# A change to a kernel

A Trainium2 kernel in raw Bass. Each change is traced through the code before it is run; then its result is given, and at the end why.

## The inputs

From the reference program:

~~~python
kernel_name = 'mk_recurrent_d2_jaxref_r8_2f5461'
~~~

The reference program's inputs, by name, type and shape:

~~~text
L0_attn_hidden_states: float32 [1, 2048, 128]
L0_attn_norm_weight: float32 [128]
L0_attn_Lambda_re: float32 [32]
L0_attn_Lambda_im: float32 [32]
L0_attn_log_step: float32 [32]
L0_attn_B_re: float32 [32, 128]
L0_attn_B_im: float32 [32, 128]
L0_attn_C_re: float32 [128, 32]
L0_attn_C_im: float32 [128, 32]
L0_attn_D: float32 [128]
L0_ffn_w_gate: float32 [352, 128]
L0_ffn_w_up: float32 [352, 128]
L0_ffn_w_down: float32 [128, 352]
L1_attn_w_attn: float32 [128, 384]
L1_attn_b_attn: float32 [384]
L1_attn_w_proj: float32 [128, 128]
L1_attn_b_proj: float32 [128]
L1_ffn_Wg: float32 [128, 8]
L1_ffn_bg: float32 [8]
L1_ffn_W1: float32 [8, 128, 512]
L1_ffn_b1: float32 [8, 512]
L1_ffn_W2: float32 [8, 512, 128]
L1_ffn_b2: float32 [8, 128]
~~~

## The kernel

This version passes the check below. Parts that the changes do not touch are left out, as marked.

~~~python
from contextlib import ExitStack
import numpy as np
import concourse.bass as bass
from concourse import mybir
F32 = mybir.dt.float32
BF16 = mybir.dt.bfloat16
I32 = mybir.dt.int32
U32 = mybir.dt.uint32
ALU = mybir.AluOpType
ACT = mybir.ActivationFunctionType
X = mybir.AxisListType.X
P = 128
L = 2048
D = 128
T = L // P
G = 4
TG = T // G
GN = L // G
S = 32
I = 352
# ... lines 21 to 24 left out
H = 16
DH = 8
HQ = 4
V1 = DH + 1
SCALE = DH ** -0.5
NP = 3
KR = 96
RM = NP * NP * DH
E = 8
F = 512
NS = T + E - 1
# ... lines 36 to 45 left out
def build(nc, a, out):
    ctx = ExitStack()
    with ctx:
        def sb(name, shape, dt=F32):
            return ctx.enter_context(nc.sbuf_tensor(name, shape, dt))
        def sem(name):
            return ctx.enter_context(nc.semaphore(name))
        def dram(name, shape, dt):
            return nc.dram_tensor(name, shape, dt).ap()
        qk_scratch = dram("qk_scratch", [2, G, NP, P, GN], BF16)
        negmax_scratch = dram("negmax_scratch", [G * HQ, NP * HQ, GN], BF16)
# ... lines 57 to 60 left out
        ident, mask_q, mask_k, zsum, lower, ones = (consts[:, i, :] for i in range(6))
        misc_c = consts[:, 6, :]
# ... lines 63 to 66 left out
        tmp = sb("tmp", [P, T, D])
        xt = sb("xt", [P, L])
# ... lines 69 to 95 left out
        pt = sb("pt", [P, 2, L])
        qv, qm = pt[:, 0, :], pt[:, 1, :]
        prob = pt[:, :, :].rearrange("p a (b n) -> p (a b) n", n=GN)
        watt = sb("watt", [P, 3 * D])
        wqk = sb("wqk", [P, 2, D])
        wproj = sb("wproj", [P, D])
        batt = sb("batt", [P, 2])
        bvp = sb("bvp", [P, 2, P])
        wg_bg = sb("wg_bg", [P, 2, E])
# ... lines 105 to 112 left out
        v9 = sb("v9", [P, T, H, V1])
        qf, ot, oot = wz, zz, w2
        oo = rho[:, :].rearrange("p (t d) -> p t d", d=D)
        qp = xqt[:, 0:NP * GN].bitcast(BF16).rearrange("p (k c n) -> p k c n", k=2, c=NP)
        pmax = sb("pmax", [P, 2, HQ * TG, G])
        nmax = sb("nmax", [P, 3, HQ * TG])
        nparts = sb("nparts", [P, TG, NP, HQ], BF16)
# ... lines 120 to 126 stand in the diff
        slot = sb("slot", [P, T], U32)
        eid = sb("eid", [P, NS])
        widx = sb("widx", [P, 2, NS], U32)
        w1, w2e, hid = (mlp_mem[:, 2 * F * i:2 * F * (i + 1)].rearrange("p (b n) -> p b n", b=2) for i in range(3))
# ... lines 131 to 136 stand in the diff
        var_ready = sem("var_ready"); std_ready = sem("std_ready")
        u_ready = sem("u_ready"); xq_ready = sem("xq_ready"); wq_ready = sem("wq_ready")
        angle_ready = sem("angle_ready"); sin_ready = sem("sin_ready"); bc_ready = sem("bc_ready")
        dt_ready = sem("dt_ready"); lamdt_ready = sem("lamdt_ready")
        pe_tr = sem("pe_tr"); tr_copied = sem("tr_copied")
        wtr = sem("wtr"); wtr_copied = sem("wtr_copied")
        gu_done = sem("gu_done"); sg_ready = sem("sg_ready"); h_ready = sem("h_ready")
        hscale_ready = sem("hscale_ready"); hv_ready = sem("hv_ready"); hround_ready = sem("hround_ready")
        hq_ready = sem("hq_ready"); hq_tr = sem("hq_tr"); hqt_ready = sem("hqt_ready")
        down_done = sem("down_done"); g0_ready = sem("g0_ready")
        ssm_pe = sem("ssm_pe"); ssm_dve = sem("ssm_dve")
# ... lines 148 to 165 stand in the diff
        ew_in = [sem(f"ew_in{i}") for i in range(2)]
        xs_in = [sem(f"xs_in{i}") for i in range(2)]
        z_ready = sem("z_ready"); xs_tr = sem("xs_tr"); xst_ready = sem("xst_ready"); hid_done = sem("hid_done"); hid_ready = sem("hid_ready")
        y_done = sem("y_done"); ys_ready = sem("ys_ready")
        ys_stored = [sem(f"ys_stored{i}") for i in range(2)]
        y_gathered = sem("y_gathered"); gate_in = sem("gate_in"); g1_ready = sem("g1_ready")
        out_ready = sem("out_ready"); out_stored = sem("out_stored")
# ... lines 173 to 179 stand in the diff
        def sets_before(u):
            return sum(TG * (g + 1) for g, _ in units[:u])
# ... lines 182 to 212 stand in the diff
                sp.dma_start(x[:, TG * i:TG * i + TG, :], x_dram[:, TG * i:TG * i + TG, :]).then_inc(x_in[i], 16)
            sp.dma_start(wgu[:, 0:NW // 2, :], a["L0_ffn_w_gate"].rearrange("(c r) d -> r c d", r=RW)).then_inc(w0_in, 16)
            sp.dma_start(wgu[:, NW // 2:NW, :], a["L0_ffn_w_up"].rearrange("(c r) d -> r c d", r=RW)).then_inc(w0_in, 16)
            sp.dma_start(wd[:, :], a["L0_ffn_w_down"]).then_inc(w0_in, 16)
            for r, (one, two) in enumerate((("re", "im"), ("im", "re"), ("im", "re"), ("re", "im"))):
                rows = slice(S * r, S * r + S)
                for c, name in enumerate(("Lambda_re", "Lambda_im", "log_step")):
                    sp.dma_start(par[rows, c:c + 1], a[f"L0_attn_{name}"].rearrange("(s o) -> s o", o=1)).then_inc(w0_in, 16)
# ... lines 221 to 234 left out
            sp.dma_start(wg_bg[:, 1, :], row("L1_ffn_bg").broadcast_to([P, E])).then_inc(w1_in, 16)
            sp.dma_start(bvp[:, 0, :], row("L1_attn_b_attn", 2 * D, 3 * D).broadcast_to([P, P])).then_inc(w1_in, 16)
            sp.dma_start(bvp[:, 1, :], row("L1_attn_b_proj").broadcast_to([P, P])).then_inc(w1_in, 16)
            sp.dma_start(qa[RM + NP:KR, :, :], a["pad_rows"][NP:, 0:H * GN].rearrange("c (h n) -> c h n", h=H)).then_inc(pads_in, 16)
            sp.wait_ge(zero_ready, 1)
            for j in range(NS):
                sp.dma_start(moe_in[j * P:(j + 1) * P, :], zero[:, :]).then_inc(moe_zeroed, 16)
            def load_q(u):
# ... lines 243 to 248 stand in the diff
                                 src.unsqueeze(0).broadcast_to([NP, DH, HQ, GN])).then_inc(qa_loaded[q], 16)
                sp.dma_start(qa[RM:RM + NP, HQ * q:HQ * q + HQ, :],
                             a["pad_rows"][NP:2 * NP, 0:HQ * GN].rearrange("c (h t) -> c h t", h=HQ)).then_inc(qa_loaded[q], 16)
            def negmax(u):
                g, q = units[u]
                sp.wait_ge(nmt_ready, u + 1)
# ... lines 255 to 281 stand in the diff
            sp.wait_ge(out_stored, 16 * G)
        @block.gpsimd
        def _(pool):
            steps = [0]
            def link(ins):
                steps[0] += 1
                ins.then_inc(pool_step, 1)
                pool.wait_ge(pool_step, steps[0])
# ... lines 290 to 323 left out
            for k in range(2):
                pool.tensor_copy(wqk[:, k, :].rearrange("p (d h) -> p d h", h=H),
                                 watt[:, k * D:(k + 1) * D].rearrange("p (h d) -> p d h", d=DH)).then_inc(wqk_ready, 1)
            pool.wait_ge(slot_ready, 1)
            pool.wait_ge(moe_zeroed, 16 * NS)
            for t in range(T):
                pool.indirect_dma_start(out=moe_in, out_offset=bass.IndirectOffsetOnAxis(ap=slot[:, t:t + 1], axis=0),
                                        in_=xn[:, t, :], in_offset=None).then_inc(moe_scattered, 16)
# ... lines 332 to 337 stand in the diff
                    pool.wait_ge(y_done, j - 1)
                    pool.wait_ge(ys_ready, j - 1)
                row = bass.IndirectOffsetOnAxis(ap=widx[:, 0, j:j + 1], axis=0)
                exp = bass.IndirectOffsetOnAxis(ap=widx[:, 1, j:j + 1], axis=0)
# ... lines 342 to 356 left out
        def _(dve):
            steps = [0]
            def link(ins):
                steps[0] += 1
                ins.then_inc(dve_step, 1)
                dve.wait_ge(dve_step, steps[0])
# ... lines 363 to 509 left out
            for t in range(T):
# ... lines 511 to 533 left out
                elif k == 2:
# ... lines 535 to 537 left out
                    dve.tensor_tensor(ug, ug, bank[5][:, :], ALU.add).then_inc(ssm_dve, 1)
                elif g >= 1:
                    residual(g - 1)
                if t >= 1:
                    round_h(t - 1)
            round_h(T - 1)
            residual(G - 1)
# ... lines 545 to 621 stand in the diff
                taken[0] += 1
                dve.wait_ge(s_done, n + 1)
                w = min(GN, (units[u][0] * TG + i + 1) * P - cc * GN)
                dve.tensor_reduce(pmax[:, u % 2, j * TG + i, cc:cc + 1], bank[n % 2][:, 0:w], X, ALU.max).then_inc(max_taken, 1)
            def max_parts(u):
                dve.wait_ge(max_taken, taken[0])
                neg, r = nmax[:, 0, :], nmax[:, 1, :]
                link(dve.tensor_reduce(neg, pmax[:, u % 2, :, 0:units[u][0] + 1], X, ALU.max, negate=True))
                if u >= 1:
                    dve.wait_ge(nparts_tr, u)
                pt3 = [nparts[:, :, cc, :].rearrange("p t h -> p h t") for cc in range(NP)]
                n3, r3 = (y.rearrange("p (h t) -> p h t", t=TG) for y in (neg, r))
                link(dve.tensor_copy(pt3[0], n3))
                link(dve.tensor_tensor(r3, n3, pt3[0], ALU.subtract))
                link(dve.tensor_copy(pt3[1], r3))
                dve.tensor_tensor(pt3[2], r3, pt3[1], ALU.subtract).then_inc(nparts_ready, 1)
# ... lines 638 to 642 left out
            def normalise(u):
# ... lines 644 to 650 left out
                for i in range(TG):
                    dst = oo[:, i, q * HQ * DH:(q + 1) * HQ * DH].rearrange("p (h d) -> p h d", d=DH)
# ... lines 653 to 664 left out
            def expert_out(j):
# ... lines 666 to 670 left out
                dve.scalar_tensor_tensor(out=ys[:, b, :], in0=bank[7][:, 0:D], scalar=0.5, in1=b2e[:, b, :],
                                         op0=ALU.mult, op1=ALU.add).then_inc(ys_ready, 1)
            for u in range(2):
                for step in max_steps(u):
                    take_max(*step)
                max_parts(u)
            for s, (u, kt) in enumerate(sets):
                if kt == 1 and u >= 1:
                    copy_out(u - 1)
                steps_here = maxima[s]
                for step in steps_here[:2]:
                    take_max(*step)
                kind, n = (jobs[s - 1] if s >= 1 else None) or (None, 0)
                if kind == "out":
# ... lines 685 to 698 stand in the diff
                dve.wait_ge(g1_ready, g + 1)
                dve.wait_ge(s1_ready, g + 1)
                link(dve.scalar_tensor_tensor(out=flat(tmp), in0=flat(xn), scalar=1.0, in1=flat(tmp), op0=ALU.add, op1=ALU.mult))
                link(dve.tensor_tensor(flat(tmp), flat(tmp), flat(up), ALU.mult))
                dve.scalar_tensor_tensor(out=flat(x), in0=flat(tmp), scalar=0.5, in1=flat(x), op0=ALU.mult, op1=ALU.add).then_inc(out_ready, 1)
            copy_out(NU - 1)
            normalise(NU - 1)
# ... lines 706 to 710 left out
        def _(act):
# ... lines 712 to 781 left out
            def copy_xt(g):
                act.wait_ge(xn2_tr, TG * (g + 1))
                act.copy(xt[:, g * GN:(g + 1) * GN], bank[g][:, :]).then_inc(xt2_ready, 1)
            for g in range(G):
                for t in range(g * TG, (g + 1) * TG):
                    act.activation(xn[:, t, :], x[:, t, :], ACT.Identity, scale=st[:, 4, t:t + 1],
                                   bias=st[:, 11, t:t + 1]).then_inc(xn_ready, 1)
# ... lines 789 to 796 stand in the diff
                    act.wait_ge(nmt_stored[u % 2], 16 * (u // 2))
                act.copy(nmt[:, u % 2, :], bank[7][0:NP * HQ, 0:GN // 2].bitcast(BF16)).then_inc(nmt_ready, 1)
            def copy_heads(g):
# ... lines 800 to 823 left out
            def store_out(j):
                act.wait_ge(ys_ready, j + 1)
                act.dma_start(moe_out[j * P:(j + 1) * P, :], ys[:, j % 2, :]).then_inc(ys_stored[j % 2], 16)
            max_rows(0)
            n = 0
            for s, (u, kt) in enumerate(sets):
# ... lines 830 to 834 left out
                for j in range(HQ):
                    act.wait_ge(st_done, n + 1)
                    if n >= 8:
                        act.wait_ge(pv_done, (n - 8) // HQ + 1)
                    act.activation(prob[:, n % 8, off:GN], bank[2 + j][:, off:GN], ACT.Exp).then_inc(p_ready, 1)
                    n += 1
                    if j == 1 and s >= 1 and jobs[s - 1]:
                        kind, k = jobs[s - 1]
                        if kind == "max":
# ... lines 844 to 855 stand in the diff
                act.activation(xn[:, tl, :], tmp[:, tl, :], ACT.Tanh, scale=0.5).then_inc(g1_ready, 1)
                if g == 0:
                    copy_heads(G - 1)
        @block.tensor
        def _(pe):
# ... lines 861 to 879 left out
            def hidden_tr(t):
# ... lines 881 to 884 left out
                for cc, (k0, w) in enumerate(KC):
                    ins = pe.transpose(bank[4][0:w, cc * P:(cc + 1) * P], hq[:, b, k0:k0 + w], ident)
                ins.then_inc(hq_tr, 1)
            def down(t):
# ... lines 889 to 892 left out
                for cc, (_, w) in enumerate(KC):
                    ins = pe.matmul(bank[6 + g % 2][:, (t % TG) * P:(t % TG + 1) * P], hqt[0:w, b, cc, :], wdt[0:w, cc, :],
                                    start=(cc == 0), stop=(cc == 2))
                ins.then_inc(down_done, 1)
            def ssm(t):
# ... lines 898 to 905 left out
                elif k == 2:
                    pe.wait_ge(ssm_dve, 4 * g + 3)
                    for i in range(TG):
                        ins = pe.matmul(bank[5][:, i * P:(i + 1) * P], w2[:, i * P:(i + 1) * P], ct[:, :], start=True, stop=True)
                    ins.then_inc(ssm_pe, 1)
            for t in range(T):
# ... lines 912 to 915 left out
                for k in range(2):
                    ins = pe.matmul(bank[2 * b + k][:, 0:I], xqt[:, t * P:(t + 1) * P], wt[:, k * I:(k + 1) * I], start=True, stop=True)
# ... lines 918 to 930 left out
            pe.wait_ge(wqk_ready, 2)
            pe.wait_ge(z0_read, G)
            def norm_tr(g):
# ... lines 934 to 963 stand in the diff
                g, q = units[u]
                n, h = n_max[0], HQ * q + j
                n_max[0] += 1
                w = min(GN, (g * TG + i + 1) * P - cc * GN)
                pe.wait_ge(ka_loaded[cc], 16 * NP)
                pe.wait_ge(qa_loaded[q], 16 * (NP + 1) * (g + 1))
# ... lines 970 to 972 left out
                ins = pe.matmul(bank[n % 2][:, 0:w], qa[0:KR, h, i * P:(i + 1) * P], ka[0:KR, h, cc * GN:cc * GN + w],
                                start=True, stop=not diag)
                if diag:
                    ins = pe.matmul(bank[n % 2][:, w - P:w], identb[:, :], maskb[:, 0, :], start=False, stop=True)
                ins.then_inc(s_done, 1)
            def key_scores(s, j):
                u, kt = sets[s]
# ... lines 980 to 986 stand in the diff
                ins = pe.matmul(bank[2 + j][:, off:GN], ka[0:KR, h, kt * P:(kt + 1) * P], qa[0:KR, h, off:GN],
                                start=True, stop=not diag)
                if diag:
                    ins = pe.matmul(bank[2 + j][:, off:off + P], identb[:, :], maskb[:, 1, :], start=False, stop=True)
                ins.then_inc(st_done, 1)
            def values(s):
                u, kt = sets[s]
                g, q = units[u]
# ... lines 995 to 1000 stand in the diff
                                    start=(kt == 0), stop=(kt == TG * (g + 1) - 1), skip_group_check=True)
                ins.then_inc(pv_done, 1)
            def bank7_read(kind, n):
                if kind == "max":
                    pe.wait_ge(nmt_ready, n + 1)
                elif kind == "out":
                    pe.wait_ge(o_ready, TG * (n + 1))
                elif kind == "heads":
# ... lines 1009 to 1019 stand in the diff
                tiles = [slice(i * P, (i + 1) * P) for i in range(TG)]
                if kind == "max":
                    pe.wait_ge(nparts_ready, n + 1)
                    for i in range(TG):
                        ins = pe.transpose(bank[7][0:NP * HQ, i * P // 2:(i + 1) * P // 2].bitcast(BF16),
                                           nparts[:, i, :, :].rearrange("p c h -> p (c h)"), identb[:, :])
                    ins.then_inc(nparts_tr, 1)
                elif kind == "out":
                    pe.wait_ge(o_copied, n + 1)
                    for tl in tiles:
                        ins = pe.transpose(bank[7][:, tl], ot[:, tl], ident)
                    ins.then_inc(o_tr, 1)
                elif kind == "heads":
                    pe.wait_ge(o_ready, TG * QG * (n + 1))
                    for i, tl in enumerate(tiles):
                        ins = pe.transpose(bank[7][:, tl], oo[:, i, :], ident)
                    ins.then_inc(oo_tr, 1)
                elif kind == "project":
                    pe.wait_ge(oot_ready, n + 1)
# ... lines 1039 to 1055 stand in the diff
                    ins.then_inc(y_done, 1)
            for step in max_steps(0):
                max_scores(*step)
            job("max", 0)
            last = ("max", 0)
# ... lines 1061 to 1077 stand in the diff
                job(*one)
                last = one
_NAMES = ["L0_attn_hidden_states", "L0_attn_norm_weight", "L0_attn_Lambda_re", "L0_attn_Lambda_im",
# ... lines 1081 to 1127 left out
~~~

## The check

Each version is built for the chip and then run in the instruction-level simulator with its race detector on. The run must end, and the outputs must be finite and agree with the reference within bounds. A version can fail by a data race, a semaphore race, a deadlock, NaN or inf, wrong values, a read of memory that it has not written, or a refusal by the build. The simulator fills memory that was never written with NaN and refuses most reads of bytes that still belong to an earlier tile.

## Change 1, to the kernel above

~~~diff
--- before.py
+++ after.py
@@ -120,7 +120,7 @@
         th, zb = xt[:, 0:F], xt[:, F:2 * F]
         nmt = sb("nmt", [NP * HQ, 2, GN], BF16)
         oden = sb("oden", [P, TG * HQ])
-        lg = pt[:, 0, 0:8 * T * E].rearrange("p (i n) -> p i n", i=8)
+        lg = tmp[:, 0:8, :]
         lsmall = sb("lsmall", [P, 8, T])
         esmall = sb("esmall", [P, 8, E])
         ecmp = xqt[:, NP * GN:NP * GN + 2 * NS * E].rearrange("p (i n) -> p i n", i=2)
@@ -131,6 +131,7 @@
         b1e = sb("b1e", [P, 2, 4])
         b2e, xs, xst, ys = (wgu_mem[:, 2 * P * i:2 * P * (i + 1)].rearrange("p (b n) -> p b n", b=2) for i in range(4))
         bank = [ctx.enter_context(nc.psum_tensor(f"bank{i}", [P, 512], F32)) for i in range(8)]
+        QG = H // HQ
         const_in = sem("const_in"); x_in = [sem(f"x_in{i}") for i in range(G)]; w0_in = sem("w0_in"); w1_in = sem("w1_in")
         dve_step = sem("dve_step"); pool_step = sem("pool_step"); act_step = sem("act_step")
         consts_ready = sem("consts_ready")
@@ -148,18 +149,17 @@
         du_ready = sem("du_ready")
         x1_ready = sem("x1_ready"); mean_ready = sem("mean_ready"); sq_ready = sem("sq_ready"); scale_ready = sem("scale_ready"); xn_ready = sem("xn_ready"); table_ready = sem("table_ready"); fine_ready = sem("fine_ready"); dn_ready = sem("dn_ready"); z0_read = sem("z0_read"); th_ready = sem("th_ready")
         xn2_ready = sem("xn2_ready"); xn2_tr = sem("xn2_tr"); xt2_ready = sem("xt2_ready")
-        qk_done = sem("qk_done"); qk_read = sem("qk_read"); parts_ready = sem("parts_ready")
-        parts_stored = sem("parts_stored")
+        qk_done, qk_read, parts_ready, parts_stored = ([sem(f"{name}{k}") for k in range(2)] for name in ("qk_done", "qk_read", "parts_ready", "parts_stored"))
         ka_loaded = [sem(f"ka_loaded{g}") for g in range(G)]
         qa_loaded = [sem(f"qa_loaded{g}") for g in range(G)]
         v_done = sem("v_done"); v_ready = sem("v_ready"); wqk_ready = sem("wqk_ready"); zero_ready = sem("zero_ready"); pads_in = sem("pads_in"); qpads_in = sem("qpads_in")
-        logits_done = sem("logits_done"); lshift_ready = sem("lshift_ready"); lexp_ready = sem("lexp_ready")
-        onehot_ready = sem("onehot_ready"); rank_done = sem("rank_done"); slot_ready = sem("slot_ready")
+        logits_done = sem("logits_done"); logits_read = sem("logits_read"); rank_read = sem("rank_read"); bank6_clear = sem("bank6_clear"); lshift_ready = sem("lshift_ready"); lexp_ready = sem("lexp_ready")
+        onehot_ready = sem("onehot_ready"); rank_done = sem("rank_done"); slot_ready = sem("slot_ready"); widx_ready = sem("widx_ready")
         moe_zeroed = sem("moe_zeroed"); moe_scattered = sem("moe_scattered")
         s_done = sem("s_done"); max_taken = sem("max_taken")
         nparts_ready = sem("nparts_ready"); nparts_tr = sem("nparts_tr"); nmt_ready = sem("nmt_ready")
         nmt_stored = [sem(f"nmt_stored{i}") for i in range(2)]
-        negmax_in = [sem(f"negmax_in{i}") for i in range(2)]
+        negmax_in = [sem(f"negmax_in{i}") for i in range(QG)]
         st_done = sem("st_done"); p_ready = sem("p_ready"); pv_done = sem("pv_done")
         o_copied = sem("o_copied"); o_tr = sem("o_tr"); o_ready = sem("o_ready")
         oo_tr = sem("oo_tr"); oot_ready = sem("oot_ready"); proj_done = sem("proj_done"); s1_ready = sem("s1_ready")
@@ -173,7 +173,6 @@
         block = ctx.enter_context(nc.Block())
         x_dram = a["L0_attn_hidden_states"].rearrange("b (t p) d -> p (b t) d", p=P)
         out_dram = out.rearrange("b (t p) d -> p (b t) d", p=P)
-        QG = H // HQ
         units = [(g, q) for g in range(G) for q in range(QG)]
         NU = len(units)
         N_W0, N_W1 = 30, 8
@@ -182,31 +181,60 @@
         def max_steps(u):
             return [(u, i, c, j) for i in range(TG) for c in range(units[u][0] + 1) for j in range(HQ)]
         sets = [(u, kt) for u, (g, _) in enumerate(units) for kt in range(TG * (g + 1))]
-        maxima, jobs = [], []
-        for u, kt in sets:
-            ahead = max_steps(u + 2) if u + 2 < NU else []
-            n = TG * (units[u][0] + 1)
-            maxima.append(ahead[len(ahead) * kt // n:len(ahead) * (kt + 1) // n])
-            g, q = units[u]
-            job = None
-            if kt == 0 and u + 1 < NU:
-                job = ("max", u + 1)
-            elif kt == 1 and u >= 1:
-                job = ("out", u - 1)
-            elif q == 0 and g >= 1 and kt in (3, 4):
-                job = ("heads" if kt == 3 else "project", g - 1)
-            jobs.append(job)
-        free = [s for s in range(sets_before(QG) + 2, len(sets) - 14) if jobs[s] is None]
-        stages = [(k, j) for j in range(NS) for k in "thy"]
+        first = [sets_before(u) for u in range(NU)]
+        LEAD = 4
+        work = [0.7 + 1.8 * min(GN, GN - (kt - TG * units[u][0]) * P) / GN for u, kt in sets]
+        price = lambda step: 0.1 + min(GN, (units[step[0]][0] * TG + step[1] + 1) * P - step[2] * GN) / GN
+        todo = [step for u in range(2, NU) for step in max_steps(u)]
+        maxima, max_done, behind = [], {}, 0.0
+        for s in range(len(sets)):
+            rates, left = [0.0], 0.0
+            for u in range(2, NU):
+                left += sum(price(step) for step in todo if step[0] == u)
+                if first[u] - LEAD > s:
+                    rates.append(left / sum(work[s:first[u] - LEAD]))
+            behind += max(rates) * work[s]
+            here = []
+            while todo and (behind > 0 or first[todo[0][0]] - LEAD - 1 <= s):
+                u = todo[0][0]
+                if u >= QG and s < first[u - QG + 1] + 2:
+                    break
+                behind -= price(todo[0])
+                here.append(todo.pop(0))
+                if not todo or todo[0][0] != u:
+                    max_done[u] = s
+            behind = min(behind, 1.0)
+            maxima.append(here)
+        assert not todo
+        jobs = [None] * len(sets)
+        def place(job, s):
+            while jobs[s]:
+                s += 1
+            jobs[s] = job
+            return s
+        for u in range(NU - 1):
+            place(("out", u), first[u + 1] + 1)
+        for u in range(1, NU):
+            at = place(("max", u), max_done[u] + 1 if u > 1 else 0)
+            assert at + 2 <= first[u] and (u + 1 not in max_done or at <= max_done[u + 1])
+        for g in range(G - 1):
+            at = place(("heads", g), first[QG * (g + 1)] + 3)
+            place(("project", g), at + 1)
+        at = 0
+        for one in (("k", 1), ("q", 1), ("logits", 0), ("v", 1), ("rank", 0), ("k", 2), ("q", 2), ("v", 2), ("k", 3), ("q", 3), ("v", 3)):
+            at = place(one, at + 1)
+        XS_START = first[QG] + 2
+        free = [s for s in range(XS_START + 2, len(sets) - 14) if jobs[s] is None]
+        stages = [(k, j) for j in range(NS) for k in ("transpose", "hidden", "output")]
         at = -2
         for n, (k, j) in enumerate(stages):
             m = max(n * (len(free) - 1) // (len(stages) - 1), at + 1)
-            while k == "y" and free[m] < free[at] + 2:
+            while k == "output" and free[m] < free[at] + 2:
                 m += 1
             jobs[free[m]] = (k, j)
             at = m
         job_set = {job: s for s, job in enumerate(jobs) if job}
-        XS_START = sets_before(QG)
+        ROUTE = job_set["rank", 0] + 1
         @block.sync
         def _(sp):
             for i in range(G):
@@ -243,6 +271,7 @@
                 g, q = units[u]
                 if g >= 1:
                     sp.wait_ge(st_done, sets_before(u - QG + 1) * HQ)
+                sp.wait_ge(parts_stored[0], 16 * (g + 1))
                 for r in range(NP):
                     src = qk_scratch[0, g, r].rearrange("(d h) t -> d h t", h=H)[:, HQ * q:HQ * q + HQ, :]
                     sp.dma_start(qa[NP * DH * r:NP * DH * (r + 1), HQ * q:HQ * q + HQ, :],
@@ -255,27 +284,34 @@
                 sp.dma_start(negmax_scratch[u], nmt[:, u % 2, :]).then_inc(nmt_stored[u % 2], 16)
                 sp.wait_ge(nmt_stored[u % 2], 16 * (u // 2 + 1))
                 sp.dma_start(qa[RM:RM + NP, HQ * q:HQ * q + HQ, :],
-                             negmax_scratch[u].rearrange("(c h) t -> c h t", c=NP)).then_inc(negmax_in[u % 2], 16)
+                             negmax_scratch[u].rearrange("(c h) t -> c h t", c=NP)).then_inc(negmax_in[q], 16)
             sp.wait_ge(ssm_dve, 4 * G)
             sp.dma_start(ka[RM:KR, :, :], a["pad_rows"].rearrange("c (h t) -> c h t", h=H)).then_inc(pads_in, 16)
-            for g in range(G):
-                for k in range(2):
-                    sp.wait_ge(parts_ready, 2 * g + k + 1)
-                    sp.dma_start(qk_scratch[k, g].rearrange("c p t -> p c t"), qp[:, k, :, :]).then_inc(parts_stored, 16)
-                sp.wait_ge(parts_stored, 32 * (g + 1))
+            def store_parts(k, g):
+                sp.wait_ge(parts_ready[k], g + 1)
+                sp.dma_start(qk_scratch[k, g].rearrange("c p t -> p c t"), qp[:, k, :, :]).then_inc(parts_stored[k], 16)
+            def load_k(g):
+                sp.wait_ge(parts_stored[1], 16 * (g + 1))
                 for r in range(NP):
                     sp.dma_start(ka[NP * DH * r:NP * DH * (r + 1), :, g * GN:(g + 1) * GN],
                                  qk_scratch[1, g].rearrange("c (d h) t -> (c d) h t", h=H)).then_inc(ka_loaded[g], 16)
-                if g == 0:
-                    for u in range(QG):
-                        load_q(u)
+            store_parts(1, 0)
+            store_parts(0, 0)
+            load_k(0)
+            for u in range(QG):
+                load_q(u)
             negmax(0)
-            negmax(1)
-            for u in range(NU):
-                if u + QG < NU:
-                    load_q(u + QG)
-                if u + 2 < NU:
-                    negmax(u + 2)
+            for s in range(len(sets)):
+                kind, n = jobs[s] or (None, 0)
+                if kind == "max":
+                    negmax(n)
+                elif kind == "q":
+                    store_parts(0, n)
+                elif kind == "k":
+                    store_parts(1, n)
+                    load_k(n)
+                if s in first[1:] and first.index(s) - 1 + QG < NU:
+                    load_q(first.index(s) - 1 + QG)
             for i in range(G):
                 sp.wait_ge(out_ready, i + 1)
                 sp.dma_start(out_dram[:, TG * i:TG * i + TG, :], x[:, TG * i:TG * i + TG, :]).then_inc(out_stored, 16)
@@ -332,6 +368,7 @@
             w1_rows = a["L1_ffn_W1"].rearrange("e d f -> (e d) f")
             w2_rows = a["L1_ffn_W2"].rearrange("e (p c) d -> (e p) (c d)", c=4)
             b1_rows = a["L1_ffn_b1"].rearrange("e (p c) -> (e p) c", c=4)
+            pool.wait_ge(widx_ready, 2)
             for j in range(NS):
                 b = j % 2
                 if j >= 2:
@@ -545,77 +582,84 @@
             rstd_of(1).then_inc(scale_ready, 1)
             dve.memset(v9[:, :, :, DH:V1], 1.0).then_inc(v_ready, 1)
             dve.wait_ge(w1_in, 16 * N_W1)
-            for g in range(G):
-                for k in range(2):
-                    n = 2 * g + k
-                    dve.wait_ge(qk_done, n + 1)
-                    dve.tensor_scalar(qf[:, :], bank[4 + n % 2][:, :], batt[:, k:k + 1], SCALE if k == 0 else 1.0,
-                                      ALU.add, ALU.mult).then_inc(qk_read, 1)
-                    dve.wait_ge(qk_read, n + 1)
-                    if g >= 1:
-                        dve.wait_ge(parts_stored, 32 * g)
-                    link(dve.tensor_copy(qp[:, k, 0, :], qf[:, :]))
-                    link(dve.tensor_tensor(qf[:, :], qf[:, :], qp[:, k, 0, :], ALU.subtract))
-                    link(dve.tensor_copy(qp[:, k, 1, :], qf[:, :]))
-                    dve.tensor_tensor(qp[:, k, 2, :], qf[:, :], qp[:, k, 1, :], ALU.subtract).then_inc(parts_ready, 1)
-                    dve.wait_ge(parts_ready, n + 1)
+            def parts(k, g, src):
+                dve.wait_ge(qk_done[k], g + 1)
+                dve.tensor_scalar(qf[:, :], src, batt[:, k:k + 1], SCALE if k == 0 else 1.0,
+                                  ALU.add, ALU.mult).then_inc(qk_read[k], 1)
+                dve.wait_ge(qk_read[k], g + 1)
+                if g >= 1:
+                    dve.wait_ge(parts_stored[k], 16 * g)
+                link(dve.tensor_copy(qp[:, k, 0, :], qf[:, :]))
+                link(dve.tensor_tensor(qf[:, :], qf[:, :], qp[:, k, 0, :], ALU.subtract))
+                link(dve.tensor_copy(qp[:, k, 1, :], qf[:, :]))
+                dve.tensor_tensor(qp[:, k, 2, :], qf[:, :], qp[:, k, 1, :], ALU.subtract).then_inc(parts_ready[k], 1)
+                dve.wait_ge(parts_ready[k], g + 1)
+            def value_bias(g, src):
                 dve.wait_ge(v_done, g + 1)
                 for i in range(TG):
                     dve.tensor_tensor(v9[:, g * TG + i, :, 0:DH],
-                                      bank[6][:, i * D:(i + 1) * D].rearrange("p (h d) -> p h d", d=DH),
+                                      src[:, i * D:(i + 1) * D].rearrange("p (h d) -> p h d", d=DH),
                                       bvp[:, 0, :].rearrange("p (h d) -> p h d", d=DH), ALU.add).then_inc(v_ready, 1)
+            parts(1, 0, bank[5][:, :])
+            parts(0, 0, bank[4][:, :])
+            value_bias(0, bank[6])
+            dve.wait_ge(v_ready, 1 + TG)
+            dve.memset(bank[6][:, :], 0.0).then_inc(bank6_clear, 1)
             lgt = [lg[:, i, :].rearrange("p (t e) -> p t e", e=E) for i in range(8)]
             logit, eq, one, rank, pre, sh = lgt[0], lgt[1], lgt[2], lgt[3], lgt[4], lgt[5]
-            mx = lsmall[:, 0, :]
-            dve.wait_ge(logits_done, 1)
-            link(dve.tensor_tensor(logit, bank[7][:, 0:T * E].rearrange("p (t e) -> p t e", e=E),
-                                   wg_bg[:, 1:2, :].broadcast_to([P, T, E]), ALU.add))
-            link(dve.tensor_reduce(mx, logit, X, ALU.max))
-            dve.tensor_tensor(lgt[6], logit, mx.unsqueeze(2).broadcast_to([P, T, E]), ALU.subtract).then_inc(lshift_ready, 1)
-            link(dve.tensor_tensor(eq, logit, mx.unsqueeze(2).broadcast_to([P, T, E]), ALU.is_equal))
-            link(dve.tensor_tensor(eq, eq, misc_c[:, 8:16].unsqueeze(1).broadcast_to([P, T, E]), ALU.mult))
-            link(dve.tensor_reduce(lsmall[:, 1, :], eq, X, ALU.max))
-            dve.tensor_tensor(one, eq, lsmall[:, 1, :].unsqueeze(2).broadcast_to([P, T, E]), ALU.is_equal).then_inc(onehot_ready, 1)
-            dve.wait_ge(lexp_ready, 1)
-            link(dve.tensor_reduce(lsmall[:, 2, :], lgt[7], X, ALU.add))
-            link(dve.reciprocal(lsmall[:, 3, :], lsmall[:, 2, :]))
-            dve.wait_ge(rank_done, 1)
-            link(dve.tensor_copy(rank, bank[7][:, 128:256].rearrange("p (t e) -> p t e", e=E)))
-            link(dve.tensor_copy(pre, bank[7][:, 256:384].rearrange("p (t e) -> p t e", e=E)))
-            src, dst, n = pre, sh, 1
-            while n < T:
+            nt, e1, e2, base = (esmall[:, i, :] for i in range(4))
+            def choose_expert():
+                mx = lsmall[:, 0, :]
+                dve.wait_ge(logits_done, 1)
+                dve.tensor_tensor(logit, bank[7][:, 0:T * E].rearrange("p (t e) -> p t e", e=E),
+                                  wg_bg[:, 1:2, :].broadcast_to([P, T, E]), ALU.add).then_inc(logits_read, 1)
+                dve.wait_ge(logits_read, 1)
+                link(dve.tensor_reduce(mx, logit, X, ALU.max))
+                dve.tensor_tensor(lgt[6], logit, mx.unsqueeze(2).broadcast_to([P, T, E]), ALU.subtract).then_inc(lshift_ready, 1)
+                link(dve.tensor_tensor(eq, logit, mx.unsqueeze(2).broadcast_to([P, T, E]), ALU.is_equal))
+                link(dve.tensor_tensor(eq, eq, misc_c[:, 8:16].unsqueeze(1).broadcast_to([P, T, E]), ALU.mult))
+                link(dve.tensor_reduce(lsmall[:, 1, :], eq, X, ALU.max))
+                dve.tensor_tensor(one, eq, lsmall[:, 1, :].unsqueeze(2).broadcast_to([P, T, E]), ALU.is_equal).then_inc(onehot_ready, 1)
+            def read_ranks():
+                dve.wait_ge(rank_done, 1)
+                dve.tensor_copy(rank, bank[7][:, 128:256].rearrange("p (t e) -> p t e", e=E)).then_inc(rank_read, 1)
+                dve.tensor_copy(pre, bank[7][:, 256:384].rearrange("p (t e) -> p t e", e=E)).then_inc(rank_read, 1)
+                dve.wait_ge(lexp_ready, 1)
+                link(dve.tensor_reduce(lsmall[:, 2, :], lgt[7], X, ALU.add))
+                link(dve.reciprocal(lsmall[:, 3, :], lsmall[:, 2, :]))
+                dve.wait_ge(rank_read, 2)
+            def totals(src, dst, n):
                 link(dve.tensor_copy(dst, src))
                 link(dve.tensor_tensor(dst[:, n:T, :], src[:, n:T, :], src[:, 0:T - n, :], ALU.add))
-                src, dst, n = dst, src, 2 * n
-            link(dve.tensor_tensor(rank[:, 1:T, :], rank[:, 1:T, :], src[:, 0:T - 1, :], ALU.add))
-            tot = src[:, T - 1, :]
-            nt, e1, e2, base = (esmall[:, i, :] for i in range(4))
-            cmp3 = ecmp[:, 0, 0:T * E].rearrange("p (e t) -> p e t", t=T)
-            link(dve.tensor_tensor(cmp3, tot.unsqueeze(2).broadcast_to([P, E, T]),
-                                   misc_c[:, 16:16 + T].unsqueeze(1).broadcast_to([P, E, T]), ALU.is_gt))
-            link(dve.tensor_reduce(nt, cmp3, X, ALU.add))
-            ends, spare, n = nt, [e1, e2, e1], 1
-            while n < E:
-                nxt = spare.pop(0)
-                link(dve.tensor_copy(nxt, ends))
-                link(dve.tensor_tensor(nxt[:, n:E], ends[:, n:E], ends[:, 0:E - n], ALU.add))
-                ends, n = nxt, 2 * n
-            link(dve.tensor_tensor(base, ends, nt, ALU.subtract))
-            link(dve.tensor_scalar(base, base, float(P), None, ALU.mult))
-            link(dve.tensor_tensor(rank, rank, base.unsqueeze(1).broadcast_to([P, T, E]), ALU.add))
-            link(dve.tensor_tensor(rank, rank, one, ALU.mult))
-            link(dve.tensor_reduce(lsmall[:, 4, :], rank, X, ALU.add))
-            link(dve.tensor_copy(slot[:, :], lsmall[:, 4, :]))
-            je = ecmp[:, 1, :].rearrange("p (j e) -> p j e", e=E)
-            link(dve.tensor_tensor(je, misc_c[:, 40:40 + NS].unsqueeze(2).broadcast_to([P, NS, E]),
-                                   ends.unsqueeze(1).broadcast_to([P, NS, E]), ALU.is_ge))
-            link(dve.tensor_reduce(eid[:, :], je, X, ALU.add))
-            link(dve.tensor_scalar(eid[:, :], eid[:, :], float(E - 1), None, ALU.min))
-            link(dve.tensor_copy(widx[:, 1, :], eid[:, :]))
-            link(dve.tensor_scalar(eid[:, :], eid[:, :], float(P), misc_c[:, 3:4], ALU.mult, ALU.add))
-            link(dve.tensor_copy(widx[:, 0, :], eid[:, :]))
-            dve.memset(bank[6][:, :], 0.0).then_inc(slot_ready, 1)
-            dve.wait_ge(slot_ready, 1)
+            def expert_tiles(src):
+                link(dve.tensor_tensor(rank[:, 1:T, :], rank[:, 1:T, :], src[:, 0:T - 1, :], ALU.add))
+                cmp3 = ecmp[:, 0, 0:T * E].rearrange("p (e t) -> p e t", t=T)
+                link(dve.tensor_tensor(cmp3, src[:, T - 1, :].unsqueeze(2).broadcast_to([P, E, T]),
+                                       misc_c[:, 16:16 + T].unsqueeze(1).broadcast_to([P, E, T]), ALU.is_gt))
+                link(dve.tensor_reduce(nt, cmp3, X, ALU.add))
+            def expert_ends():
+                ends, n = nt, 1
+                for nxt in (e1, e2, e1):
+                    link(dve.tensor_copy(nxt, ends))
+                    link(dve.tensor_tensor(nxt[:, n:E], ends[:, n:E], ends[:, 0:E - n], ALU.add))
+                    ends, n = nxt, 2 * n
+                link(dve.tensor_tensor(base, ends, nt, ALU.subtract))
+                link(dve.tensor_scalar(base, base, float(P), None, ALU.mult))
+            def token_slots():
+                link(dve.tensor_tensor(rank, rank, base.unsqueeze(1).broadcast_to([P, T, E]), ALU.add))
+                link(dve.tensor_tensor(rank, rank, one, ALU.mult))
+                link(dve.tensor_reduce(lsmall[:, 4, :], rank, X, ALU.add))
+                dve.tensor_copy(slot[:, :], lsmall[:, 4, :]).then_inc(slot_ready, 1)
+            def tile_experts():
+                je = ecmp[:, 1, :].rearrange("p (j e) -> p j e", e=E)
+                link(dve.tensor_tensor(je, misc_c[:, 40:40 + NS].unsqueeze(2).broadcast_to([P, NS, E]),
+                                       e1.unsqueeze(1).broadcast_to([P, NS, E]), ALU.is_ge))
+                link(dve.tensor_reduce(eid[:, :], je, X, ALU.add))
+                link(dve.tensor_scalar(eid[:, :], eid[:, :], float(E - 1), None, ALU.min))
+                dve.tensor_copy(widx[:, 1, :], eid[:, :]).then_inc(widx_ready, 1)
+                dve.wait_ge(widx_ready, 1)
+                link(dve.tensor_scalar(eid[:, :], eid[:, :], float(P), misc_c[:, 3:4], ALU.mult, ALU.add))
+                dve.tensor_copy(widx[:, 0, :], eid[:, :]).then_inc(widx_ready, 1)
             taken = [0]
             def take_max(u, i, cc, j):
                 n = taken[0]
@@ -685,14 +729,38 @@
                     normalise(n)
                 elif kind == "project":
                     add_bias(n)
-                elif kind == "y":
+                elif kind == "output":
                     expert_out(n)
-                if s >= 2 and (jobs[s - 2] or (None,))[0] == "h":
+                elif kind == "q":
+                    parts(0, n, bank[7][:, :])
+                elif kind == "k":
+                    parts(1, n, bank[7][:, :])
+                elif kind == "v":
+                    value_bias(n, bank[7])
+                elif kind == "logits":
+                    choose_expert()
+                elif kind == "rank":
+                    read_ranks()
+                if s == ROUTE + 1:
+                    totals(pre, sh, 1)
+                    totals(sh, pre, 2)
+                elif s == ROUTE + 2:
+                    totals(pre, sh, 4)
+                    totals(sh, pre, 8)
+                    expert_tiles(pre)
+                elif s == ROUTE + 3:
+                    expert_ends()
+                elif s == ROUTE + 4:
+                    token_slots()
+                elif s == ROUTE + 5:
+                    tile_experts()
+                if s >= 2 and (jobs[s - 2] or (None,))[0] == "hidden":
                     expert_hidden(jobs[s - 2][1])
-                for step in steps_here[2:]:
-                    take_max(*step)
-                if kt == TG * (units[u][0] + 1) - 1 and u + 2 < NU:
-                    max_parts(u + 2)
+                for v, step in enumerate(steps_here):
+                    if v >= 2:
+                        take_max(*step)
+                    if step == max_steps(step[0])[-1]:
+                        max_parts(step[0])
             def combine(g):
                 tl = slice(g * TG, (g + 1) * TG)
                 flat = lambda y: y[:, tl, :].rearrange("p t d -> p (t d)")
@@ -789,8 +857,6 @@
                 if g >= 1:
                     copy_xt(g - 1)
             copy_xt(G - 1)
-            act.wait_ge(lshift_ready, 1)
-            act.activation(lg[:, 7, :], lg[:, 6, :], ACT.Exp).then_inc(lexp_ready, 1)
             def max_rows(u):
                 act.wait_ge(nparts_tr, u + 1)
                 if u >= 2:
@@ -844,12 +910,17 @@
                             max_rows(k)
                         elif kind == "heads":
                             copy_heads(k)
-                        elif kind == "t":
+                        elif kind == "transpose":
                             copy_slots(k)
-                        elif kind == "h":
+                        elif kind == "hidden":
                             expert_tanh(k)
-                    if j == 1 and s >= 2 and (jobs[s - 2] or (None,))[0] == "y":
-                        store_out(jobs[s - 2][1])
+                    if j == 1 and s >= 2:
+                        kind, k = jobs[s - 2] or (None, 0)
+                        if kind == "output":
+                            store_out(k)
+                        elif kind == "logits":
+                            act.wait_ge(lshift_ready, 1)
+                            act.activation(lg[:, 7, :], lg[:, 6, :], ACT.Exp).then_inc(lexp_ready, 1)
             for g in range(G):
                 tl = slice(g * TG, (g + 1) * TG)
                 act.wait_ge(gate_in, g + 1)
@@ -934,30 +1005,21 @@
                 for t in range(g * TG, (g + 1) * TG):
                     pe.wait_ge(xn_ready, T + t + 1)
                     pe.transpose(bank[g][:, (t % TG) * P:(t % TG + 1) * P], xn[:, t, :], ident).then_inc(xn2_tr, 1)
-            norm_tr(0)
-            for g in range(G):
-                if g + 1 < G:
-                    norm_tr(g + 1)
-                pe.wait_ge(xt2_ready, g + 1)
-                for k in range(2):
-                    n = 2 * g + k
-                    if n >= 2:
-                        pe.wait_ge(qk_read, n - 1)
-                    pe.matmul(bank[4 + n % 2][:, :], wqk[:, k, :], xt[:, g * GN:(g + 1) * GN],
-                              start=True, stop=True).then_inc(qk_done, 1)
-                if g >= 1:
-                    pe.wait_ge(v_ready, 1 + TG * g)
+            def product(k, g, dst):
+                pe.matmul(dst, wqk[:, k, :], xt[:, g * GN:(g + 1) * GN], start=True, stop=True).then_inc(qk_done[k], 1)
+            def value_product(g, dst):
                 for i in range(TG):
                     t = g * TG + i
-                    ins = pe.matmul(bank[6][:, i * D:(i + 1) * D], xt[:, t * P:(t + 1) * P], watt[:, 2 * D:3 * D], start=True, stop=True)
+                    ins = pe.matmul(dst[:, i * D:(i + 1) * D], xt[:, t * P:(t + 1) * P], watt[:, 2 * D:3 * D], start=True, stop=True)
                 ins.then_inc(v_done, 1)
-            for t in range(T):
-                ins = pe.matmul(bank[7][:, t * E:(t + 1) * E], xt[:, t * P:(t + 1) * P], wg_bg[:, 0, :], start=True, stop=True)
-            ins.then_inc(logits_done, 1)
-            pe.wait_ge(onehot_ready, 1)
-            pe.matmul(bank[7][:, 128:256], lower, lg[:, 2, :], start=True, stop=True)
-            pe.matmul(bank[7][:, 256:384], ones, lg[:, 2, :], start=True, stop=True).then_inc(rank_done, 1)
-            pe.wait_ge(slot_ready, 1)
+            norm_tr(0)
+            pe.wait_ge(xt2_ready, 1)
+            product(1, 0, bank[5][:, :])
+            product(0, 0, bank[4][:, :])
+            value_product(0, bank[6])
+            for g in range(1, G):
+                norm_tr(g)
+            pe.wait_ge(xt2_ready, G)
             pe.wait_ge(pads_in, 32)
             n_max = [0]
             def max_scores(u, i, cc, j):
@@ -980,7 +1042,7 @@
                 g, q = units[u]
                 off, h = max(0, (kt - TG * g) * P), HQ * q + j
                 if kt == 0 and j == 0:
-                    pe.wait_ge(negmax_in[u % 2], 16 * (u // 2 + 1))
+                    pe.wait_ge(negmax_in[q], 16 * (g + 1))
                 if s >= 1:
                     pe.wait_ge(p_ready, HQ * (s - 1) + j + 1)
                 diag = kt >= TG * g
@@ -995,6 +1057,10 @@
                 off = max(0, (kt - TG * g) * P)
                 if kt == 0 and u >= 1:
                     pe.wait_ge(o_copied, u)
+                if s == 0:
+                    pe.wait_ge(bank6_clear, 1)
+                if q == 0 and kt == TG * g:
+                    pe.wait_ge(v_ready, 1 + TG * (g + 1))
                 for j in range(HQ):
                     pe.wait_ge(p_ready, HQ * s + j + 1)
                     ins = pe.matmul(bank[6][32 * j:32 * j + V1, off:GN], v9[:, kt, HQ * q + j, :], prob[:, (HQ * s + j) % 8, off:GN],
@@ -1009,11 +1075,19 @@
                     pe.wait_ge(oot_ready, n + 1)
                 elif kind == "project":
                     pe.wait_ge(s1_ready, n + 1)
-                elif kind == "t":
+                elif kind in ("q", "k"):
+                    pe.wait_ge(qk_read["qk".index(kind)], n + 1)
+                elif kind == "v":
+                    pe.wait_ge(v_ready, 1 + TG * (n + 1))
+                elif kind == "logits":
+                    pe.wait_ge(logits_read, 1)
+                elif kind == "rank":
+                    pe.wait_ge(rank_read, 2)
+                elif kind == "transpose":
                     pe.wait_ge(xst_ready, n + 1)
-                elif kind == "h":
+                elif kind == "hidden":
                     pe.wait_ge(z_ready, 4 * (n + 1))
-                elif kind == "y":
+                elif kind == "output":
                     pe.wait_ge(ys_ready, n + 1)
             def job(kind, n):
                 b = n % 2
@@ -1039,17 +1113,29 @@
                     for tl in tiles:
                         ins = pe.matmul(bank[7][:, tl], oot[:, tl], wproj[:, :], start=True, stop=True)
                     ins.then_inc(proj_done, 1)
-                elif kind == "t":
+                elif kind in ("q", "k"):
+                    product("qk".index(kind), n, bank[7][:, :])
+                elif kind == "v":
+                    value_product(n, bank[7])
+                elif kind == "logits":
+                    for t in range(T):
+                        ins = pe.matmul(bank[7][:, t * E:(t + 1) * E], xt[:, t * P:(t + 1) * P], wg_bg[:, 0, :], start=True, stop=True)
+                    ins.then_inc(logits_done, 1)
+                elif kind == "rank":
+                    pe.wait_ge(onehot_ready, 1)
+                    pe.matmul(bank[7][:, 128:256], lower, lg[:, 2, :], start=True, stop=True)
+                    pe.matmul(bank[7][:, 256:384], ones, lg[:, 2, :], start=True, stop=True).then_inc(rank_done, 1)
+                elif kind == "transpose":
                     pe.wait_ge(xs_in[b], 16 * (n // 2 + 1))
                     pe.transpose(bank[7][:, 0:P], xs[:, b, :], ident).then_inc(xs_tr, 1)
-                elif kind == "h":
+                elif kind == "hidden":
                     pe.wait_ge(ew_in[b], 64 * (n // 2 + 1))
                     pe.wait_ge(xst_ready, n + 1)
                     w1c = w1[:, b, :].rearrange("p (n c) -> p c n", c=4)
                     for cc, tl in enumerate(tiles):
                         ins = pe.matmul(bank[7][:, tl], w1c[:, cc, :], xst[:, b, :], start=True, stop=True)
                     ins.then_inc(hid_done, 1)
-                elif kind == "y":
+                elif kind == "output":
                     pe.wait_ge(hid_ready, n + 1)
                     for cc, tl in enumerate(tiles):
                         ins = pe.matmul(bank[7][:, 0:D], hid[:, b, tl], w2e[:, b, tl], start=(cc == 0), stop=(cc == 3))
@@ -1061,17 +1147,24 @@
             for step in max_steps(1):
                 max_scores(*step)
             for s, (u, kt) in enumerate(sets):
-                here = maxima[s]
-                for j in range(HQ):
-                    key_scores(s, j)
-                    for step in here[len(here) * j // HQ:len(here) * (j + 1) // HQ]:
+                here, slots = maxima[s], 4 if jobs[s] else 3
+                def some_maxima(i):
+                    for step in here[len(here) * i // slots:len(here) * (i + 1) // slots]:
                         max_scores(*step)
+                key_scores(s, 0)
+                key_scores(s, 1)
+                some_maxima(0)
+                key_scores(s, 2)
+                key_scores(s, 3)
+                some_maxima(1)
                 if s >= 1:
                     values(s - 1)
+                some_maxima(2)
                 if jobs[s]:
                     bank7_read(*last)
                     job(*jobs[s])
                     last = jobs[s]
+                    some_maxima(3)
             values(len(sets) - 1)
             for one in (("out", NU - 1), ("heads", G - 1), ("project", G - 1)):
                 bank7_read(*last)
~~~

### Trace

1. Hunks in order.
- `lg` moves from `pt` to `tmp[:, 0:8, :]`. `QG` is defined earlier.
- `qk_done`, `qk_read`, `parts_ready` and `parts_stored` become pairs. New: `logits_read`, `rank_read`, `bank6_clear`, `widx_ready`, and four `negmax_in`.
- The schedule is rewritten: paced `maxima`, and jobs `k/q/v/logits/rank` on bank 7. `XS_START` goes from 16 to 18.
- SP: `store_parts`, `load_k`, `load_q` and `negmax` follow set order. Pool: waits `widx_ready`.
- DVE: projections and routing are cut into functions run between sets. ACT: the logits Exp moves to two sets after the job.
- PE: only group 0 is projected up front; groups 1 to 3 are jobs; `slot_ready` goes, `bank6_clear` and a `v_ready` wait arrive; maxima are interleaved anew.

2. Sets. Units have 4, 8, 12, 16 sets per group, so `first` = 0,4,8,12,16,24,32,40,48,60,...,144 and there are 160 sets. Work in a group-0 unit is 2.5, 2.05, 1.6, 1.15. A group-0 unit's maxima cost 11.6, a group-1 unit's 29.2.

3. Pacing by hand. At s=0 the largest rate is u=4's, 52.4/21.9 = 2.39; `behind` = 5.98 and 11 steps of u=2 go out. At s=1, five more finish it: `max_done[2]`=1. Unit 3 takes s=2, 3, 4: `max_done[3]`=4. At s=4 and 5 the break `s < first[u - QG + 1] + 2` holds u=4 until s=6. Unit 4 runs from 6 to 11, where `first[4]-LEAD-1`=11 forces the rest: `max_done[4]`=11. Later units span several sets each.

4. Jobs. `max` 1, 2, 3, 4 land at 0, 2, 6 (5 is `out` 0), 12. `out` 1, 2, 3 at 9, 13, 17. Then k1=1, q1=3, logits=4, v1=7, rank=8, k2=10, q2=11, v2=14, k3=15, q3=16, v3=18. Both placement asserts hold for these: 6+2 ≤ 12, 6 ≤ 11, 12+2 ≤ 16.

5. Can `max_parts(u+1)` wait for a transpose that PE reaches only after further maxima? It waits `nparts_tr`, whose job must be at most `max_done[u+1]`. Equality, with maxima of u+2 following in the same set, could be a cycle. Here 2 against 4 and 6 against 11 are strict, and the longer later units leave more distance. No cycle.

6. SP order. Set 1: `store_parts(1,1)`, `load_k(1)`; set 2: `negmax(2)`; set 3: `store_parts(0,1)`; set 4: `load_q(4)`. `load_q(4)` waits `parts_stored[0]` ≥ 32, which q1's store in set 3 supplies, and `st_done` ≥ 16, which is sets 0 to 3. PE first needs `qa_loaded[0]` at 128 in set 6, after that. Middle: `load_q(8)` is at s=24, q2 was at 11. Late: `load_q(12)` is at 60, q3 at 16. `negmax(4)` at 12 precedes PE's wait at 16. SP never stands before something PE needs earlier.

7. Counts. `negmax_in[q]` gets one DMA per group, and the next group's follows a `max` job that PE reaches only after its wait for 16(g+1), so no partial sum of two DMAs can meet it; the Trainium skill warns of exactly that when two transfers in flight share a semaphore. `parts_stored[k]` likewise has one store in flight, since `parts` waits `16*g` before rewriting `qp`.

8. Bank 7. Each job first runs `bank7_read(*last)`. For `q`/`k` that waits `qk_read[..] >= n+1`; `parts` increments it on the instruction that reads the bank. `v`: 1+TG(n+1), four reads per group. Logits: `logits_read`; rank: `rank_read` 2, after both copies. Every job is thereby separated from the last one's reader.

9. Banks 4, 5, 6. Group 0 uses 5, 4, 6. `key_scores` writes 4 and 5 after `negmax_in`, which follows `qa_loaded`, `parts_ready` and so both reads (k's read precedes q's on DVE, and ka is waited too). Bank 6: the memset follows `v_ready` 5, and `values(0)` waits `bank6_clear`. Banks 0 to 3: `pe.wait_ge(xt2_ready, G)` precedes the score writes. ACT's `copy_xt(0)` needs no PE product, so PE's wait for `xt2_ready` 1 is met.

10. `xt` lives longer, while `th`, `zb` = `xt[:, 0:1024]`. Does expert work overwrite a pending projection's input? Columns 0 to 1023 are read by group 0 up front and by k1, q1, logits, v1 at 1, 3, 4, 7. The first expert transpose is at set 20 or later, with `hidden` after it on the same queue, and `hid_done` follows. Matmuls complete in program order, so those columns are finished.

11. `lg` in `tmp`: 8×128 per partition, and T*E = 128, so shapes agree. The old place was `prob`, which Exp now fills at the same time; the move answers that. The printed later uses are ACT's Tanh on `tmp` and DVE's `combine`, after all sets. `normalise` and `add_bias` are partly left out. The first `project` is at 20 or later, whereas routing ends at set 14. Whether `normalise(0)` touches `tmp` is not printed; its printed lines name `oo`.

12. Routing chain. DVE `choose_expert` runs in iteration 5; ACT's Exp in set 6; PE's rank at 8 after `onehot_ready`; `read_ranks` at 9 waits `lexp_ready`, already due. `ROUTE`=9: totals 1, 2 at 10; 4, 8 and tiles at 11; ends at 12; slots at 13; indices at 14. Buffers alternate pre→sh→pre→sh→pre, so `expert_tiles(pre)` has the final sum. `expert_ends` goes e1, e2, e1, and `tile_experts` reads `e1`: right. `one` reaches `token_slots` ordered through `onehot_ready`, PE and `rank_done`.

13. Index write: `widx[:,1,:]` increments to 1 and is waited before `eid` is rewritten; `widx[:,0,:]` gives 2, and Pool waits 2. Scatter waits `slot_ready`, on the instruction that writes `slot`.

14. Removed wait: PE no longer waits `slot_ready`. It protected bank 6's clear (now `bank6_clear`), `v9` (now `v_ready` at kt = TG*g; v1 at 7 against set 20, v3 at 18) and bank 7 (step 8).

15. PE and DVE interleaving. `copy_out(u-1)` waits for values issued in set first[u]; DVE has already taken that set's maxima. `values` at kt=0 waits `o_copied` one set later, and DVE copies before that set's maxima. ACT's Exp for set s needs `values(s-2)`, issued in set s-1. From ACT, `values(s-1)` needs only the previous set. No cycle.

16. Expert jobs: 69 stages over the free sets from 20 to 145, which still hold about a hundred entries. An `output` is at least two sets after `hidden`, and `expert_hidden` runs on DVE in that second set. `ecmp` starts at column 1536 of `xqt`, just past `qp`.

17. Weighing: no printed line yields a fault. The riskiest access is routing in `tmp` amid unit normalisation, then the late `xt` reads against `th`/`zb`; the second closes by PE order before `hid_done`, the first against `add_bias` by routing ending before `project`, and against `normalise` only if its left-out lines keep off `tmp`. The forecast is a pass, with the left-out bodies as the remaining doubt.

Verdict before the run: it passes the check (chance of passing: 80 in 100).

### Result

The version deadlocked.

~~~text
DeadlockException: Deadlock detected!
simulate(): machine quiescent with 25 timeline(s) still parked — deadlock:
  Core 0: PE waits for DVE, DVE waits for PE.
  Core 0: PE is stuck at I-8161 (Matmult, kernel.py:1141): hid_ready (Sem215) is 1 and must be >= 2. DVE I-2274 (TensorScalarPtr, kernel.py:707) would add 1, but comes 1 instruction after I-2272, where DVE is stuck; 21 more instructions would add to it.
  Core 0: DVE is stuck at I-2272 (TensorReduce, kernel.py:669): s_done (Sem186) is 186 and must be >= 187. PE I-8168 (Matmult, kernel.py:1035) would add 1, but comes 5 instruction
~~~

## Trying a fix

PE waits in the `output` 1 job for `hid_ready` 2. DVE would supply it in `expert_hidden`, but stands before it in `take_max`, at `s_done` 187. PE issues that score, I-8168, only behind the job; the message is cut there. In iteration s DVE takes `steps_here[:2]` before reading job s-1 and before `expert_hidden`. PE's new split puts only `3 * len(here) // 4` maxima before job s: none of one, one of two. So a set with one or two maxima closes a cycle; from three on, two come first. `bank7_read(*last)` has the same flaw whenever DVE must read the job of set s-1. The line setting `slots` set it off. A repair can issue DVE's first two maxima before `bank7_read` and the job; choosing the slot count there cures both waits and leaves DVE's order alone.

~~~diff
--- before.py
+++ after.py
@@ -1148,5 +1148,5 @@
                 max_scores(*step)
             for s, (u, kt) in enumerate(sets):
-                here, slots = maxima[s], 4 if jobs[s] else 3
+                here, slots = maxima[s], 4 if jobs[s] and len(maxima[s]) > 2 else 3
                 def some_maxima(i):
                     for step in here[len(here) * i // slots:len(here) * (i + 1) // slots]:
~~~

With one or two maxima, three slots place them all before the job, and `some_maxima(3)` becomes an empty slice. With three or more, at least two still precede it. Scores keep their order and count, and DVE reaches each taking before it needs the job's successor. The moved scores need only earlier takings. What remains is a fault later in the run, in left-out bodies or in memory reuse, which the deadlock hid. Chance of passing: 86 in 100.

The patched version passed the check.

The pass confirms that no run-stopping wait remains. Splitting at "> 2" cures the fault. It gives up a score behind the job in sets of one or two; capping DVE's first takings would also mend it. The patched version was not run on a chip. "a set with one or two maxima closes a cycle" holds where DVE owes its job something; "need only earlier takings" omits `ka_loaded` and `qa_loaded`, and it rests on lines of `max_scores` that are left out, since no printed line there waits for a taking.

## Why change 1 failed

The deciding rule is in the code: two in-order instruction streams must not each hold, behind a wait, what the other waits for. Before the change PE spread all of a set's maxima over the four `key_scores` calls, ahead of `values` and the job. Any number of early takings by DVE was then covered. A chip would hang too; the Trainium skill's page on debugging hangs lists unsatisfiable semaphore waits as a cause.

The trace in hindsight. Step 16 met the place and stopped short: "An `output` is at least two sets after `hidden`, and `expert_hidden` runs on DVE in that second set." It assumed that the same set suffices, without laying DVE's order beside PE's three slots, job and fourth slot. Step 15's "No cycle" covered only `copy_out`, `values` and Exp.

Step 8 is also incomplete: it showed that `bank7_read` prevents overlap, not that its wait is always met. After a job in the preceding set, such as k2=10 before q2=11, the read is released by DVE after its first two maxima. The same cycle is possible when the later job's set holds one or two; this run got past sets 10 and 11, so it did not strike there. The patched version closes that case as well.

The count places the stall: units 0 to 3 have 64 maxima and units 4 to 6 have 96, so the 187th is the 27th of unit 7's 32.

To carry over. When a job is interleaved with a variable number of work steps on two in-order engines, compare how many steps the consumer takes before releasing the job with how many the producer issues before it, for the shortest lengths (here 1 and 2) and the smallest allowed gap.
